# A change to a kernel

A Trainium2 kernel in raw Bass. Each change is traced through the code before it is run; then its result is given, and at the end why.

## The inputs

From the reference program:

~~~python
kernel_name = 'mk_gnn_preln_d4_gnn_r8_b7fc9b'
~~~

The reference program's inputs, by name, type and shape:

~~~text
x: float32 [384, 1024]
src: int32 [6144]
dst: int32 [6144]
edge_type_5: int32 [6144]
edge_weight: float32 [6144]
L0_gnn_edge_type_weights: float32 [4]
L0_gnn_wq: float32 [1024, 1024]
L0_gnn_bq: float32 [1024]
L0_gnn_wk: float32 [1024, 1024]
L0_gnn_bk: float32 [1024]
L0_gnn_wv: float32 [1024, 1024]
L0_gnn_bv: float32 [1024]
L0_gnn_wiq: float32 [1024, 1024]
L0_gnn_biq: float32 [1024]
L0_gnn_wik: float32 [1024, 1024]
L0_gnn_bik: float32 [1024]
L0_gnn_wiv: float32 [1024, 1024]
L0_gnn_biv: float32 [1024]
L0_gnn_wo: float32 [1024, 1024]
L0_gnn_bo: float32 [1024]
L1_gnn_W1: float32 [1024, 1500]
L1_gnn_b1: float32 [1500]
L1_gnn_W2: float32 [1500, 1024]
L1_gnn_b2: float32 [1024]
L2_gnn_W_self0: float32 [1024, 1024]
L2_gnn_W_neigh0: float32 [1024, 1024]
L2_gnn_b0: float32 [1024]
L2_gnn_W_self1: float32 [1024, 1024]
L2_gnn_W_neigh1: float32 [1024, 1024]
L2_gnn_b1: float32 [1024]
L3_gnn_bias: float32 [1024]
~~~

## The kernel

This version passes the check below. Parts that the changes do not touch are left out, as marked.

~~~python
from contextlib import ExitStack
import concourse.bass as bass
from concourse import mybir
ALU = mybir.AluOpType
ACT = mybir.ActivationFunctionType
F32 = mybir.dt.float32
F32R = mybir.dt.float32r
I32 = mybir.dt.int32
BF16 = mybir.dt.bfloat16
F16 = mybir.dt.float16
P = 128
BANK = 512
EPS = 1e-5
FAR = -3.0e37
# ... lines 15 to 18 left out
def gnn_stack(nc, x, src, dst, etype, eweight, etw, wq, bq, wk, bk, wv, bv, wiq, biq, wik, bik, wiv, biv,
              wo, bo, w1, b1, w2, b2, wself0, wneigh0, sb0, wself1, wneigh1, sb1, b3, out):
    N, F = x.shape
    NT, KT = N // P, F // P
    E = src.shape[0]
    G = E // P
    MID = w1.shape[1]
    MT = -(-MID // P)
    LASTM = MID - (MT - 1) * P
    H = 16
    D = F // H
# ... lines 30 to 36 stand in the diff
    GU = BANK // P
    U_DUPS = G // GU
    assert G * GROUP_BITS + LOWEST < 254 and E % P == 0 and N == NT * P and D == 64 and KT == 8
    with ExitStack() as ctx:
        def sb(name, shape, dt=F32):
            return ctx.enter_context(nc.sbuf_tensor(name, shape, dt))
        def sem(name):
            return ctx.enter_context(nc.semaphore(name))
        x_sb = sb("x_sb", [P, NT, F])
        tmp = sb("tmp", [P, NT * F])
# ... lines 47 to 53 left out
        mask = sb("mask", [P, NT, N])
# ... lines 55 to 61 left out
        prob_own = sb("prob_own", [P, NT * N])
        cells_own = sb("cells_own", [P, 4 * N])
# ... lines 64 to 70 left out
        ROWS = dict(q=0, iq=8, k=16, ik=24, v=32, iv=40, mid=48, s0=48 + MT)
        NB = ROWS["s0"] + KT
        bias_rows = sb("bias_rows", [NB, P])
        bias = sb("bias", [P, NB])
# ... lines 75 to 85 left out
        nmx = sb("nmx", [P, AHEAD * NT])
        rs = sb("rs", [P, AHEAD * NT])
        rinv = sb("rinv", [P, AHEAD * NT])
        ones32 = sb("ones32", [P, P])
        part = sb("part", [P, 1])
        ps = ctx.enter_context(nc.psum_tensor("ps", [P, 8, BANK], F32))
        cells = [nc.dram_tensor(f"cells{c}", [N * N + P, CELL], F32, kind="Internal") for c in range(CHAINS)]
        tmp_n = tmp[:, :].rearrange("p (t f) -> p t f", t=NT)
        tmp_t = tmp[:, :].rearrange("p (k n) -> p k n", n=N)
        a_t = [t[:, :].rearrange("p (k n) -> p k n", n=N) for t in (a_hi, a_lo)]
        v_n = [t[:, :].rearrange("p (t f) -> p t f", t=NT) for t in (a_hi, a_lo)]
        b_t = [t[:, :].rearrange("p (k n) -> p k n", n=N) for t in (b_hi, b_lo)]
        b_n = [t[:, :].rearrange("p (t f) -> p t f", t=NT) for t in (b_hi, b_lo)]
        c_n = [c_act[:, j * NT * F:(j + 1) * NT * F].rearrange("p (t f) -> p t f", t=NT) for j in range(2)]
        q2 = [c_act[:, j * NT * F:(j + 1) * NT * F].rearrange("p (k n) -> p k n", n=N) for j in range(2)]
        k2 = [d_act[:, j * NT * F:(j + 1) * NT * F].rearrange("p (k n) -> p k n", n=N) for j in range(2)]
# ... lines 102 to 108 stand in the diff
        mask_tmp = [tmp[:, 2 * CELL * N:2 * CELL * N + N], tmp[:, 2 * CELL * N + N:2 * CELL * N + 2 * N],
                    cells_own[:, CELL * N:CELL * N + N]]
        brow = mask[:, :, :].rearrange("p t n -> p (t n)")[:, 0:F]
        QUADS = 4
# ... lines 113 to 122 left out
        def prob(h, t, c=slice(0, N)):
            return prob_tiles[h % AHEAD][:, t * N + c.start:t * N + c.stop]
        def stat(buf, h, t=None):
            c = h % AHEAD * NT
            return buf[:, c:c + NT] if t is None else buf[:, c + t:c + t + 1]
# ... lines 128 to 140 left out
        def as32(ap):
            return ap.bitcast(F32)
        def landings(u):
            return 16 * (QUADS * U_W1 // SLOTS + (u - U_W1) // SLOTS + 1)
        LAYER_IN = [a_t, b_t, a_t, b_t, a_t, b_t, q2]
        LAYER_OUT = [b_t, q2, b_t, k2, b_t]
        BIAS_COL = [ROWS[r] for r in ("q", "iq", "k", "ik", "v")]
        CONSTS = 10
        PARTS = [(t, slice(c, c + BANK)) for c in range(0, F, BANK) for t in range(NT)]
        FIRST_BANKS = (4, 5, 0, 1, 2, 3, 6, 7)
        TAKE_AT = (2, 4, 7)
        PAIR = 2 * P
        PAIRS = KT // 2
# ... lines 154 to 157 left out
        LAST_TURN, LAST_OUT = (6, 0, 2), (7, 1, 3)
# ... lines 159 to 199 left out
        mask_ready = sem("mask_ready")
        wedge_ready = sem("wedge_ready")
# ... lines 202 to 222 left out
        sc_up = sem("sc_up")
        sc_read = sem("sc_read")
        exp_done = sem("exp_done")
        rinv_ready = sem("rinv_ready")
        p_ready = sem("p_ready")
        pt_up = sem("pt_up")
# ... lines 229 to 234 stand in the diff
        x1_ready = sem("x1_ready")
        x2_ready = sem("x2_ready")
        x3_ready = sem("x3_ready")
# ... lines 238 to 258 left out
        def _(sp_):
# ... lines 260 to 262 left out
            def load_turned(L, o, s):
# ... lines 264 to 267 left out
                for a in range(QUADS):
                    part_ = slice(a * QW, (a + 1) * QW)
# ... lines 270 to 335 left out
        def _(eng):
# ... lines 337 to 342 left out
            eng.tensor_scalar(outside[:, :], iota_i[:, 0:1], -1.0, float(N * N), ALU.mult, ALU.add).then_inc(consts, 1)
# ... lines 344 to 350 left out
            eng.memset(as32(blank), 0.0).then_inc(blank_up, 1)
            eng.wait_ge(blank_up, 1)
            for c in range(CHAINS):
                eng.wait_ge(landed[1 if c == 0 else 3], 16 * QUADS)
                eng.dma_start(cells[c][:, :].rearrange("(p r) a -> p (r a)", p=P), as32(blank)).then_inc(blanked[c], 16)
# ... lines 356 to 360 left out
            def add_row(n, row):
                for t in range(NT):
                    wait_normed(eng, n, t)
                    eng.dma_start(x_sb[:, t, :], row.partition_broadcast(P), accum_op=ALU.add).then_inc(xb_added, 16)
# ... lines 365 to 367 left out
            eng.tensor_tensor(sp[:, 1, :], sp[:, 3, :], sp[:, 1, :], ALU.subtract).then_inc(soft_step, 1)
            for g in range(G):
# ... lines 370 to 375 left out
                eng.indirect_dma_start(cells[c][:, :], bass.IndirectOffsetOnAxis(place[:, g:g + 1], 0), rows[:, g, :], None,
                                       bounds_check=N * N + P - 1, oob_is_err=True,
                                       compute_op=ALU.add).then_inc(added[c], 16)
            tables = [d[0:N * N, :].rearrange("(t p m) a -> t p (m a)", p=P, m=N) for d in cells]
            strips = [slice(j * CELL * P, (j + 1) * CELL * P) for j in range(STRIPS)]
            for tiles in ((0, 1), (2,)):
                for c in range(CHAINS):
                    eng.wait_ge(added[c], 16 * (G // CHAINS))
                    for t in tiles:
                        if c:
                            eng.wait_ge(cells_read[t], 16 * STRIPS * c)
                        for m in strips:
                            if c:
                                eng.dma_start(cells_in[t][:, m], tables[c][t][:, m],
                                              accum_op=ALU.add).then_inc(cells_read[t], 16)
# ... lines 391 to 393 left out
            for t in range(NT):
                away = mask[:, t, :]
                link(eng.tensor_scalar(away, iota[:, :], -float(t * P), part[:, 0:1], ALU.add, ALU.is_equal))
                link(eng.tensor_scalar(away, away, -1.0, -FAR, ALU.add, ALU.mult))
            eng.wait_ge(soft_step, 3)
            link(eng.tensor_tensor(sp[:, 3, :], sp[:, 3, :], sp[:, 2, :], ALU.add))
            link(eng.tensor_scalar(sp[:, 3, :], sp[:, 3, :], 1.0 / SCALE, None, ALU.mult))
            for t in range(NT):
                eng.wait_ge(cells_read[t], 16 * STRIPS * CHAINS)
                cell = cells_in[t].rearrange("p (m a) -> p m a", a=CELL)
                away, (t2, t3) = mask[:, t, :], mask_tmp[:2]
# ... lines 405 to 407 left out
                for c in range(1, ETYPES):
                    link(eng.tensor_scalar(t3, kind, float(c << 23), sp[:, 3, c - 1:c], ALU.is_equal, ALU.mult))
                    link(eng.tensor_tensor(t2, t2, t3, ALU.add))
                link(eng.tensor_scalar(t3, cell[:, :, 1], 0.0, None, ALU.is_equal))
                link(eng.tensor_tensor(away, away, t3, ALU.mult))
# ... lines 413 to 423 stand in the diff
                eng.tensor_tensor(d, as32(d), ident[:, :], ALU.add).then_inc(adj_ready, 1)
            add_row(1, b2)
            eng.wait_ge(h_up, HALF * NT)
            for t in range(NT):
                d = adj[:, t, t * P:(t + 1) * P]
                eng.tensor_tensor(d, as32(d), ident[:, :], ALU.subtract).then_inc(adj_ready, 1)
            add_row(2, sb1)
            eng.wait_ge(brow_in, 16)
            for t in range(NT):
                wait_normed(eng, 3, t)
                for c in (slice(0, N), slice(N, F)):
                    eng.tensor_tensor(x_sb[:, t, c], x_sb[:, t, c], brow[:, c], ALU.add).then_inc(xb_ready, 1)
        @block.scalar
        def _(eng):
            def hi_of_unit(u, s, slot_free=True):
                if isinstance(u, int) and u >= U_W1:
# ... lines 440 to 443 left out
                    eng.activation(d, r, ACT.Copy).then_inc(w_hi, 1)
                else:
# ... lines 446 to 448 left out
                    eng.activation(ring_hi[:, s, :], flipped(s), ACT.Copy).then_inc(w_hi, 1)
            def norms(n):
# ... lines 451 to 455 left out
                for t in range(NT):
# ... lines 457 to 460 left out
                    if t < NORM_ACT[n]:
                        eng.wait_ge(coef_up, n * NT + t + 1)
                        eng.activation(normed(n, t), x_cols(n, t), ACT.Identity, scale=rstd[:, t:t + 1],
                                       bias=nshift[:, t:t + 1]).then_inc(normed_act, 1)
            def first_tiles_hi(dst):
                for t in range(NT):
                    if t < NT - 1:
# ... lines 468 to 471 left out
                        eng.activation(tmp_n[:, t, :], x_sb[:, t, :], ACT.Identity, scale=rstd[:, t:t + 1],
                                       bias=nshift[:, t:t + 1]).then_inc(normed_act, 1)
# ... lines 474 to 498 left out
            eng.dma_start(bias_rows[ROWS["mid"]:ROWS["mid"] + MT - 1, :],
                          b1[0:full].rearrange("(k p) -> k p", p=P)).then_inc(bias_in, 16)
            r = ROWS["mid"] + MT - 1
# ... lines 502 to 508 left out
            eng.activation(bias[:, :], ps[:, 7, 0:NB], ACT.Copy).then_inc(small_read, 1)
            eng.wait_ge(turned_small, 2)
            eng.activation(idx[:, :, :], ps[:, 6, 0:5 * G].rearrange("p (a g) -> p a g", a=5), ACT.Copy)\
# ... lines 512 to 516 left out
            def degree_rows():
                eng.wait_ge(deg_rows_up, 1)
                for j, row in enumerate((row_isd, row_inv)):
                    eng.activation(row[:, :], ps[:, j, 0:N], ACT.Copy).then_inc(deg_rows, 1)
            def take_cells(t):
                eng.wait_ge(cells_read[t], 16 * STRIPS * CHAINS)
                cell = cells_in[t].rearrange("p (m a) -> p m a", a=CELL)
                eng.activation(adj[:, t, :], cell[:, :, 1], ACT.Copy).then_inc(adj_raw, 1)
                eng.activation(wedge[:, t, :], cell[:, :, 2], ACT.Copy).then_inc(wedge_ready, 1)
            def softplus_steps():
# ... lines 527 to 529 left out
                eng.activation(sp[:, 2, :], sp[:, 1, :], ACT.Ln, bias=1.0).then_inc(soft_step, 1)
            def turned_out(L, u, o, s):
                eng.wait_ge(w_used, u + 1)
                src_ = ps[:, 4 + s % 2:5 + s % 2, 0:N]
                row = bass.ds(o + BIAS_COL[L], 1)
                eng.activation(LAYER_OUT[L][0][:, bass.ds(o, 1), :], src_, ACT.Identity,
                               bias=bias[:, row]).then_inc(acc_hi, 1)
            def v_out_hi(i, t):
                if t < NT - 1:
                    eng.wait_ge(v_up, i * (NT - 1) + t + 1)
# ... lines 540 to 570 stand in the diff
                    for c in range(CHAINS):
                        eng.wait_ge(blanked[c], 16)
                if L == 0:
                    for o in range(KT):
                        hi_of_unit(o + 2, (o + 2) % SLOTS)
                        turned_out(L, o, o, o % SLOTS)
                elif L == 4:
# ... lines 578 to 583 left out
                elif L < 5:
# ... lines 585 to 588 left out
                else:
                    for i in range(PAIRS):
                        for j in range(2):
                            hi_of_unit(L * KT + 2 * i + 2 + j, (2 * i + 2 + j) % SLOTS)
                        if L == 6 and i == PAIRS - 1:
                            degree_rows()
                        if L == 5:
                            for t in range(NT):
                                v_out_hi(i, t)
# ... lines 598 to 606 stand in the diff
                    eng.wait_ge(m_lo, n - SLOTS + 1)
                b = ROWS["mid"] + o if n < MT else ROWS["s0"] + o
                t = tmp_t[0:rows, n % SLOTS, :]
                eng.activation(t, ps[0:rows, 4 + n % 2, 0:N], ACT.Relu, bias=bias[0:rows, b:b + 1]).then_inc(m_r, 1)
                eng.wait_ge(m_r, n + 1)
                eng.activation(dst[0][0:rows, o, :], t, ACT.Copy).then_inc(m_hi, 1)
            def aggregated_hi(n, dst):
                for k in range(KT):
                    eng.wait_ge(g_m, n + k + 1)
                    eng.activation(dst[0][:, k, :], tmp_t[:, k, :], ACT.Copy).then_inc(g_hi, 1)
# ... lines 617 to 625 left out
            def rows_hi(n, u_last, dst, scaled):
                for half in range(HALF):
                    for t in range(NT):
# ... lines 629 to 635 left out
                        eng.activation(d, q, ACT.Copy, scale=scale).then_inc(z_hi, 1)
# ... lines 637 to 640 left out
            aggregated_hi(KT, b_t)
            for o in range(KT):
                hi_of_unit(U_S0 + 2 * o + 2, (2 * o + 2) % SLOTS)
                relu_tile(MT + o, o, U_S0 + 2 * o + 1, k2)
                hi_of_unit(U_S0 + 2 * o + 3, (2 * o + 3) % SLOTS)
            eng.wait_ge(wedge_turned, NT)
            for k in range(NT):
                eng.activation(b_t[0][:, k, :], wedge[:, k, :], ACT.Copy).then_inc(wedge_hi, 1)
# ... lines 649 to 653 left out
            for t in range(NT):
# ... lines 655 to 657 left out
                if t < NORM_ACT[3]:
                    eng.wait_ge(coef_up, n + 1)
                    eng.activation(tmp_n[:, t, 0:N], x_sb[:, t, 0:N], ACT.Identity, scale=rstd[:, t:t + 1],
                                   bias=nshift[:, t:t + 1]).then_inc(normed_act, 1)
# ... lines 662 to 664 left out
        def _(eng):
# ... lines 666 to 677 left out
            def lo_of_unit(u, s):
                eng.wait_ge(w_hi, u + 1)
                if isinstance(u, int) and u >= U_W1:
                    d, r, h = (unit_part(u, b) for b in (ring_lo, raw, ring_hi))
                    eng.tensor_tensor(d, r, as32(h), ALU.subtract).then_inc(w_lo, 1)
# ... lines 683 to 708 left out
            def first_tile_lo(t, dst):
                for half in range(HALF):
                    c = slice(half * BANK, (half + 1) * BANK)
                    eng.wait_ge(n_hi, t * HALF + half + 1)
                    eng.scalar_tensor_tensor(dst[1][:, t, c], tmp_n[:, t, c], 0.0, as32(dst[0][:, t, c]), ALU.max,
                                             ALU.subtract).then_inc(n_lo, 1)
            def turn_lo(n, tiles, dst):
                banks = TURN_BANKS[n // KT]
                for k in tiles:
                    eng.wait_ge(t_hi, n + k + 1)
                    eng.scalar_tensor_tensor(dst[1][:, k, :], ps[:, banks[k % len(banks)], 0:N], 0.0, as32(dst[0][:, k, :]),
                                             ALU.max, ALU.subtract).then_inc(t_lo, 1)
# ... lines 721 to 739 left out
            eng.scalar_tensor_tensor(stage[:, 4 * P:5 * P], stage[:, 0:P], float(N), stage[:, P:2 * P],
                                     ALU.mult, ALU.add).then_inc(ids_flat, 1)
            def codes():
# ... lines 743 to 747 left out
                link(eng.tensor_tensor(c0, et, c0, ALU.add))
                link(eng.tensor_scalar(c1, iota[:, 0:G], float(GROUP_BITS), float(LOWEST), ALU.mult, ALU.add))
                link(eng.tensor_tensor(c0, c0, c1, ALU.add))
# ... lines 751 to 753 left out
                link(eng.tensor_tensor(w_left[:, :], w, shares[:, :, 1], ALU.subtract))
                link(eng.tensor_copy(shares[:, :, 2], w_left[:, :]))
                link(eng.tensor_tensor(w_left[:, :], w_left[:, :], shares[:, :, 2], ALU.subtract))
# ... lines 757 to 764 left out
            def fill_rows(u):
                g4 = slice(GU * u, GU * (u + 1))
                eng.wait_ge(keys_read, GU * (u + 1))
                link(eng.tensor_scalar(last_of[:, :], alike[:, g4], 1.0, None, ALU.is_equal))
                link(eng.scalar_tensor_tensor(moved[:, :], idx[:, 4, g4], outside[:, 0:1], last_of[:, :], ALU.subtract,
                                              ALU.mult))
                eng.tensor_scalar(place[:, g4], moved[:, :], outside[:, 0:1], None, ALU.add)
# ... lines 772 to 774 left out
                eng.tensor_reduce(rows[:, g4, 2], sums[:, :, 1:4], mybir.AxisListType.X, ALU.add).then_inc(rows_up, 1)
            def degrees():
                eng.wait_ge(deg_up, 1)
                dcol = ps[:, 7, 0:2 * NT].rearrange("p (t a) -> p t a", a=2)[:, :, 0]
                link(eng.tensor_scalar(col_isd[:, 0:NT], dcol, 1.0, None, ALU.add))
                eng.reciprocal(col_isd[:, 0:NT], col_isd[:, 0:NT]).then_inc(isd_sq, 1)
                link(eng.tensor_scalar(col_inv[:, 0:NT], dcol, 1.0, None, ALU.max))
                eng.reciprocal(col_inv[:, 0:NT], col_inv[:, 0:NT]).then_inc(deg_read, 1)
# ... lines 783 to 786 left out
            def turned_out(L, u, o, s):
                eng.wait_ge(acc_hi, u + 1)
                hi, lo = (LAYER_OUT[L][j][:, bass.ds(o, 1), :] for j in range(2))
# ... lines 790 to 829 stand in the diff
                        flip(u + 3, (u + 3) % SLOTS, 16 * QUADS * ((u + 3) // SLOTS + 1))
                        lo_of_unit(u + 2, (u + 2) % SLOTS)
                        turned_out(L, u, o, o % SLOTS)
# ... lines 833 to 838 left out
                elif L == 4:
# ... lines 840 to 846 left out
                elif L < 5:
# ... lines 848 to 853 left out
                else:
                    for i in range(PAIRS):
# ... lines 856 to 862 left out
                        if L == 5 and i == PAIRS - 2:
                            v = 6 * KT + 1
                            flip(v, v % SLOTS, 16 * QUADS * (v // SLOTS + 1), False)
                        for t in range(NT):
# ... lines 867 to 883 stand in the diff
                                else:
                                    eng.wait_ge(w_used, L * KT + 2 * i + 2)
                                if i == 0 and t == 0:
                                    eng.wait_ge(xb_added, 16 * NT)
                                eng.tensor_tensor(x_sb[:, t, c], pair_out(i, t), x_sb[:, t, c],
                                                  ALU.add).then_inc(x1_ready, 1)
                                eng.wait_ge(x1_ready, i * NT + t + 1)
                                part_stats(t, i, PAIR)
                                if i == PAIRS - 1:
                                    variance(t, NT * HALF + i * NT + t + 1, PAIRS)
# ... lines 894 to 903 left out
            def aggregated_lo(n, row, dst):
                eng.wait_ge(n_lo, (n // KT + 1) * len(PARTS))
                for k in range(KT + 1):
                    if k < KT:
                        eng.wait_ge(g_up, n + k + 1)
                        bank = FIRST_BANKS[k] if n == 0 else 6 + k % 2
                        eng.tensor_tensor(tmp_t[:, k, :], ps[:, bank, 0:N], row[:, :], ALU.mult).then_inc(g_m, 1)
                    if k:
                        eng.wait_ge(g_hi, n + k)
                        eng.tensor_tensor(dst[1][:, k - 1, :], tmp_t[:, k - 1, :], as32(dst[0][:, k - 1, :]),
                                          ALU.subtract).then_inc(g_lo, 1)
            def relu_lo(n, o, dst, rows=P):
                eng.wait_ge(m_hi, n + 1)
                eng.tensor_tensor(dst[1][0:rows, o, :], tmp_t[0:rows, n % SLOTS, :], as32(dst[0][0:rows, o, :]),
                                  ALU.subtract).then_inc(m_lo, 1)
# ... lines 919 to 930 left out
            def rows_lo(n, dst, scaled):
                for half in range(HALF):
                    for t in range(NT):
# ... lines 934 to 937 left out
                        if scaled:
                            last = eng.scalar_tensor_tensor(lo, q, col_isd[:, t:t + 1], as32(hi), ALU.mult,
                                                            ALU.subtract)
                        else:
                            last = eng.tensor_tensor(lo, q, as32(hi), ALU.subtract)
                        last.then_inc(z_lo, 1)
            def take_aggregated(b, blocks, half, t, col, ready):
                eng.wait_ge(h_up, blocks + b + 1)
                xs = x_sb[:, t, half * BANK:(half + 1) * BANK]
                eng.scalar_tensor_tensor(xs, ps[:, 6 + b % 2, :], col[:, t:t + 1], xs, ALU.mult,
                                         ALU.add).then_inc(ready, 1)
# ... lines 949 to 1022 left out
        def _(eng):
            def mm3(out_, l, r, first, last):
                eng.matmul(out_, l[0], r[0], start=first, stop=False)
                eng.matmul(out_, l[1], r[0], start=False, stop=False)
                return eng.matmul(out_, l[0], r[1], start=False, stop=last)
            eng.wait_ge(consts, 3)
            def turn(n, tiles, norm):
                banks = TURN_BANKS[n // KT]
                for k in range(tiles):
                    if k >= len(banks):
                        eng.wait_ge(t_lo, n + k - len(banks) + 1)
                    for t in range(NT):
                        if k == 0:
                            wait_normed(eng, norm, t)
                        tr = eng.transpose(ps[:, banks[k % len(banks)], t * P:(t + 1) * P], tmp_n[:, t, k * P:(k + 1) * P],
                                           ident[:, :])
                    tr.then_inc(t_up, 1)
            turn(0, KT, 0)
            def small():
# ... lines 1042 to 1044 left out
                for j in range(5):
                    tr = eng.transpose(ps[:, 6, j * G:(j + 1) * G], stage[:, j * P:(j + 1) * P], ident[0:G, 0:G])
                tr.then_inc(turned_small, 1)
                eng.wait_ge(small_read, 2)
            def keys(u):
                if u >= 2:
                    eng.wait_ge(rows_up, u - 1)
                for j in range(GU):
                    g = GU * u + j
                    tr = eng.transpose(ps[:, 6 + u % 2, j * P:(j + 1) * P],
                                       idx[:, 4, g:g + 1].to_broadcast([P, P]), ident[:, :])
                tr.then_inc(keys_up, 1)
            def shares_of(u):
                eng.wait_ge(keys_read, GU * (u + 1))
                for j in range(GU):
                    mm = eng.matmul(ps[:, 6 + u % 2, 4 * j:4 * j + 4], same_key[:, u % 2, j, :],
                                    shares[:, GU * u + j, :], start=True, stop=True)
                mm.then_inc(shares_up, 1)
            def degrees():
                eng.wait_ge(adj_raw, NT)
                for t in range(NT):
                    for s in range(NT):
                        mm = eng.matmul(ps[:, 7, 2 * t:2 * t + 2], adj[:, s, t * P:(t + 1) * P],
                                        ones[:, 0:2], start=s == 0, stop=s == NT - 1)
                mm.then_inc(deg_up, 1)
            def degree_rows():
                eng.wait_ge(deg_ready, 1)
                eng.wait_ge(deg_read, 1)
                for j, col in enumerate((col_isd, col_inv)):
                    for t in range(NT):
                        tr = eng.transpose(ps[:, j, t * P:(t + 1) * P], col[:, t:t + 1].to_broadcast([P, P]),
                                           ident[:, :])
                tr.then_inc(deg_rows_up, 1)
            def turn_wedge():
                eng.wait_ge(wedge_ready, NT)
                for k in range(NT):
                    for t in range(NT):
                        tr = eng.transpose(ps[:, k, t * P:(t + 1) * P], wedge[:, t, k * P:(k + 1) * P], ident[:, :])
                tr.then_inc(wedge_up, 1)
            def ring(s, k, m=P):
                return [b[:, s, k * P:k * P + m] for b in (ring_hi, ring_lo)]
            def turned_unit(L, u, s, bank_free=True, x_split=False):
# ... lines 1087 to 1091 left out
                for k in range(KT):
                    if k == KT - 1 and L in (1, 3, 5):
                        eng.wait_ge(acc_free, L * KT)
                    if x_split:
# ... lines 1096 to 1108 stand in the diff
                        eng.wait_ge(pt_lo, (h - 1) * NT + j + 1)
# ... lines 1110 to 1125 stand in the diff
                eng.wait_ge(w_lo, u + 2)
                if i == 0:
# ... lines 1128 to 1134 stand in the diff
                        eng.wait_ge(deg_read, 1)
                        eng.wait_ge(isd_sq, 1)
                    if i * NT + t >= 4:
# ... lines 1138 to 1144 stand in the diff
                        mm.then_inc(v_up if L == 5 else y_up, 1)
                    else:
                        mm.then_inc(w_used, 2)
                    if L == 5 and i == 0 and t == 1:
                        degrees()
# ... lines 1150 to 1156 stand in the diff
                        u = L * KT + o
                        turned_unit(L, u, u % SLOTS, u >= 2, u == 0)
                        if u == 0:
                            small()
# ... lines 1161 to 1164 left out
                elif L == 4:
                    for o in range(KT):
                        turned_unit(L, L * KT + o, o % SLOTS)
                elif L < 5:
# ... lines 1169 to 1171 left out
                else:
                    for i in range(PAIRS):
                        if L == 6 and i == PAIRS - 1:
                            eng.wait_ge(w_lo, U_W1)
                            degree_rows()
# ... lines 1177 to 1189 stand in the diff
                        eng.wait_ge(n_lo, parts + NT * (k // (KT // HALF) + 1))
                    if k >= 2:
                        eng.wait_ge(g_m, n + k - 1)
                    for s in range(NT):
                        for j in range(2):
                            mm = eng.matmul(ps[:, 6 + k % 2, 0:N], act[j][:, s, k * P:(k + 1) * P], adj[:, s, :],
                                            start=s == 0 and j == 0, stop=s == NT - 1 and j == 1)
                    mm.then_inc(g_up, 1)
            def aggregate_first(act):
                for s in range(NT):
                    for k in range(KT):
                        bank = FIRST_BANKS[k]
                        if k % (KT // HALF) == 0:
                            eng.wait_ge(n_lo, s * HALF + k // (KT // HALF) + 1)
                        if s == 0 and bank == 0:
                            eng.wait_ge(deg_rows, 2)
                        if s == 0 and bank >= 4:
                            eng.wait_ge(x1_ready, NT * PAIRS - 7 + bank)
                        for j in range(2):
                            mm = eng.matmul(ps[:, bank, 0:N], act[j][:, s, k * P:(k + 1) * P], adj[:, s, :],
                                            start=s == 0 and j == 0, stop=s == NT - 1 and j == 1)
                        if s == NT - 1:
                            mm.then_inc(g_up, 1)
            def first_units(act):
                eng.wait_ge(w_lo, U_W1 + 2)
                for k in range(KT):
                    eng.wait_ge(g_lo, k + 1)
                    for n in range(2):
                        if n == 1 and k == 0:
                            eng.wait_ge(g_m, 2)
                        mm = mm3(ps[:, 4 + n, 0:N], ring((U_W1 + n) % SLOTS, k), [b[:, k, :] for b in act], k == 0,
                                 k == KT - 1)
                        if k == KT - 1:
                            mm.then_inc(w_used, 1)
            def relu_unit(n, u, act, first, last, m=P, counts=None):
# ... lines 1225 to 1228 left out
                for k in range(KT):
                    if counts is not None:
                        eng.wait_ge(counts[0], counts[1] + k + 1)
                    mm = mm3(ps[0:m, 4 + n % 2, 0:N], ring(s, k, m), [b[:, k, :] for b in act],
                             first and k == 0, last and k == KT - 1)
                mm.then_inc(w_used, 1)
            def rows_layer(act, u0, tiles, lastrows, ready, up, bank_free):
                for k in range(tiles):
# ... lines 1237 to 1240 left out
                    for half in range(HALF):
                        for t in range(NT):
                            if k == 0:
                                bank_free(half * NT + t)
                            mm = mm3(ps[:, 2 * t + half, :], [a[0:r, k, t * P:(t + 1) * P] for a in act],
                                     [b[0:r, u % SLOTS, half * BANK:(half + 1) * BANK] for b in (ring_hi, ring_lo)],
                                     k == 0, k == tiles - 1)
                            if half * NT + t == HALF * NT - 1:
                                mm.then_inc(w_used, 1)
                            elif k == tiles - 1:
                                mm.then_inc(up, 1)
            def aggregate_rows(b, half, t, act, done):
                if b >= 2:
                    eng.wait_ge(done, b - 1)
                for s in range(NT):
                    for j in range(2):
                        mm = eng.matmul(ps[:, 6 + b % 2, :], adj[:, s, t * P:(t + 1) * P],
                                        act[j][:, s, half * BANK:(half + 1) * BANK],
                                        start=s == 0 and j == 0, stop=s == NT - 1 and j == 1)
                mm.then_inc(h_up, 1)
# ... lines 1261 to 1296 left out
            for k in range(RESIDENT):
                u = U_S1 + k
                eng.wait_ge(w_lo, u + 1)
                for half in range(HALF):
                    for t in range(NT):
                        if k == 0:
                            eng.wait_ge(z_lo, HALF * NT + half * NT + t + 1)
                        mm = mm3(ps[:, 2 * t + half, :], [a[:, k, t * P:(t + 1) * P] for a in k2],
# ... lines 1305 to 1310 left out
            def self_block(t, half):
                for k in range(RESIDENT, KT):
                    u = U_S1 + k
                    eng.wait_ge(w_lo, u + 1)
                    mm = mm3(ps[:, 2 * t + half, :], [a[:, k, t * P:(t + 1) * P] for a in k2],
# ... lines 1316 to 1318 left out
            def turn_last(t):
# ... lines 1320 to 1324 left out
                for k in range(NT):
                    tr = eng.transpose(ps[:, LAST_TURN[t], k * P:(k + 1) * P], tmp_n[:, t, k * P:(k + 1) * P],
                                       ident[:, :])
                tr.then_inc(t_up, 1)
            def last_layer(t):
                eng.wait_ge(t_lo, 2 * KT + t + 1)
                for k in range(NT):
                    mm = mm3(ps[:, LAST_OUT[t], 0:N], [a[:, k, t * P:(t + 1) * P] for a in a_t],
# ... lines 1333 to 1363 left out
    shape = arrays["in_x_dram"].shape
# ... lines 1365 to 1368 left out
~~~

## The check

Each version is built for the chip and then run in the instruction-level simulator with its race detector on. The run must end, and the outputs must be finite and agree with the reference within bounds. A version can fail by a data race, a semaphore race, a deadlock, NaN or inf, wrong values, a read of memory that it has not written, or a refusal by the build. The simulator fills memory that was never written with NaN and refuses most reads of bytes that still belong to an earlier tile.

## Change 1, to the kernel above

~~~diff
--- before.py
+++ after.py
@@ -30,7 +30,7 @@
     SCALE = float(D) ** -0.5
     HALF = F // BANK
     SLOTS = 4
-    AHEAD = 3
+    AHEAD = 4
     CELL = 3
     CHAINS = 3
     STRIPS = N // P
@@ -102,7 +102,9 @@
         m_t = [t[:, 0:MT * N].rearrange("p (k n) -> p k n", n=N) for t in (c_act, d_act)]
         stage_i = mask[0:G, :, :].rearrange("p t n -> p (t n)").bitcast(I32)
         stage = wedge[0:G, :, :].rearrange("p t n -> p (t n)")
-        prob_tiles = [tmp[:, j * NT * N:(j + 1) * NT * N] for j in range(2)] + [prob_own[:, :]]
+        prob_tiles = [tmp[:, j * NT * N:(j + 1) * NT * N] for j in range(2)] \
+            + [prob_own[:, :], cells_own[:, 0:NT * N]]
+        heads_out = [tmp[:, (2 * NT + j) * N:(2 * NT + j + 1) * N] for j in range(2)]
         code = [wedge[:, 2, P + j * G:P + (j + 1) * G] for j in range(2)]
         blank = d_act[:, 0:(N * N + P) // P * CELL]
         cells_in = [tmp[:, 0:CELL * N], tmp[:, CELL * N:2 * CELL * N], cells_own[:, 0:CELL * N]]
@@ -229,6 +231,9 @@
         pt_hi = sem("pt_hi")
         pt_lo = sem("pt_lo")
         pv_up = sem("pv_up")
+        o_sum = sem("o_sum")
+        end_hi = sem("end_hi")
+        end_lo = sem("end_lo")
         o_hi = sem("o_hi")
         o_lo = sem("o_lo")
         y_up = sem("y_up")
@@ -413,11 +418,29 @@
                 eng.tensor_tensor(away, away, t2, ALU.add).then_inc(mask_ready, 1)
                 eng.wait_ge(mask_ready, t + 1)
             add_row(0, bo)
-            for h in range(H):
+            def scale_probs(h):
                 for t in range(NT):
                     eng.wait_ge(rinv_ready, h + 1)
                     eng.tensor_scalar(prob(h, t), prob(h, t), stat(rinv, h, t), 1.0, ALU.mult,
                                       ALU.mult).then_inc(p_ready, 1)
+            def heads_hi(g):
+                eng.wait_ge(o_sum, 2 * g + 2)
+                eng.tensor_copy(q2[0][:, g, :], heads_out[g % 2]).then_inc(o_hi, 1)
+            def heads_lo(g):
+                eng.wait_ge(o_hi, g + 1)
+                eng.tensor_tensor(q2[1][:, g, :], heads_out[g % 2], as32(q2[0][:, g, :]),
+                                  ALU.subtract).then_inc(o_lo, 1)
+            scale_probs(0)
+            scale_probs(1)
+            for g in range(H // 2 - 1):
+                scale_probs(2 * g + 2)
+                if g:
+                    heads_hi(g - 1)
+                scale_probs(2 * g + 3)
+                if g:
+                    heads_lo(g - 1)
+            heads_hi(H // 2 - 2)
+            heads_lo(H // 2 - 2)
             eng.wait_ge(deg_up, 1)
             for t in range(NT):
                 d = adj[:, t, t * P:(t + 1) * P]
@@ -540,31 +563,28 @@
                 else:
                     eng.wait_ge(w_used, 5 * KT + 2 * i + 2)
                 eng.activation(v_n[0][:, t, i * PAIR:(i + 1) * PAIR], pair_out(i, t), ACT.Copy).then_inc(v_hi, 1)
-            def exps(h):
-                for t in range(NT):
-                    eng.wait_ge(sc_read, h * NT + t + 1)
+            def exp_of(h, t):
+                if h < H:
+                    eng.wait_ge(sc_read, 2 * (NT * (h // 2) + t) + h % 2 + 1)
                     eng.activation(prob(h, t), prob(h, t), ACT.Exp, bias=stat(nmx, h, t), scale=-1.0,
                                    accum_out=stat(rs, h, t)).then_inc(exp_done, 1)
-            def probs_hi(h, par):
+            def probs_hi(h):
                 for j in range(NT):
                     eng.wait_ge(pt_up, h * NT + j + 1)
-                    eng.activation(b_t[0][:, par * NT + j, :], ps[:, 3 + j, 0:N], ACT.Copy).then_inc(pt_hi, 1)
-            def heads_hi(h, pair, par):
-                r = slice(D * par, D * par + D)
-                eng.wait_ge(pv_up, h + 1)
-                b = ROWS["iv"] + pair
-                eng.activation(q2[0][r, bass.ds(pair, 1), :], ps[r, 6 + par:7 + par, 0:N],
-                               ACT.Identity, bias=bias[r, b:b + 1]).then_inc(o_hi, 1)
+                    eng.activation(b_t[0][:, h % 2 * NT + j, :], ps[:, 4 + j, 0:N], ACT.Copy).then_inc(pt_hi, 1)
             for L in range(len(TURNED)):
                 if L == 6:
-                    for h in range(H):
-                        if h:
-                            heads_hi(h - 1, (h - 1) // 2, (h - 1) % 2)
-                        if h + 1 < H:
-                            probs_hi(h + 1, (h + 1) % 2)
-                        if h + AHEAD < H:
-                            exps(h + AHEAD)
-                    heads_hi(H - 1, (H - 1) // 2, (H - 1) % 2)
+                    for g in range(H // 2):
+                        exp_of(2 * g + 2, 0)
+                        exp_of(2 * g + 2, 1)
+                        probs_hi(2 * g)
+                        exp_of(2 * g + 2, 2)
+                        exp_of(2 * g + 3, 0)
+                        exp_of(2 * g + 3, 1)
+                        probs_hi(2 * g + 1)
+                        exp_of(2 * g + 3, 2)
+                    eng.wait_ge(o_sum, H)
+                    eng.activation(q2[0][:, H // 2 - 1, :], heads_out[(H // 2 - 1) % 2], ACT.Copy).then_inc(end_hi, 1)
                 if L == 2:
                     softplus_steps()
                 if L == 3:
@@ -598,9 +618,8 @@
                                 if i == 0 and t == 2:
                                     isd_roots()
                                 if i == PAIRS - 1:
-                                    if t == NT - 1:
-                                        probs_hi(0, 0)
-                                    exps(t)
+                                    for h, s in (((0, 0), (0, 1)), ((0, 2), (1, 0), (1, 1), (1, 2)), ())[t]:
+                                        exp_of(h, s)
             def relu_tile(n, o, u, dst, rows=P):
                 eng.wait_ge(w_used, u + 1)
                 if n >= SLOTS:
@@ -790,40 +809,47 @@
                 src_ = ps[:, 4 + s % 2:5 + s % 2, 0:N]
                 eng.scalar_tensor_tensor(lo, src_, bias[:, bass.ds(o + BIAS_COL[L], 1)], as32(hi), ALU.add,
                                          ALU.subtract).then_inc(acc_free, 1)
-            def mask_scores(h):
-                for t in range(NT):
-                    eng.wait_ge(sc_up, h * NT + t + 1)
-                    eng.tensor_tensor_reduce(prob(h, t), ps[:, t, 0:N], mask[:, t, :], -SCALE, -FAR, ALU.add, ALU.min,
-                                             stat(nmx, h, t)).then_inc(sc_read, 1)
+            def mask_block(g, t):
+                if g < H // 2:
+                    for p in range(2):
+                        h, bank = 2 * g + p, 2 * ((NT * g + t) % 2) + p
+                        eng.wait_ge(sc_up, 2 * (NT * g + t) + p + 1)
+                        eng.tensor_tensor_reduce(prob(h, t), ps[:, bank, 0:N], mask[:, t, :], -SCALE, -FAR, ALU.add,
+                                                 ALU.min, stat(nmx, h, t)).then_inc(sc_read, 1)
             def row_sums(h):
-                eng.wait_ge(exp_done, h * NT + NT)
-                eng.reciprocal(stat(rinv, h), stat(rs, h)).then_inc(rinv_ready, 1)
-            def probs_lo(h, par):
+                if h < H:
+                    eng.wait_ge(exp_done, h * NT + NT)
+                    eng.reciprocal(stat(rinv, h), stat(rs, h)).then_inc(rinv_ready, 1)
+            def probs_lo(h):
                 for j in range(NT):
                     eng.wait_ge(pt_hi, h * NT + j + 1)
-                    eng.tensor_tensor(b_t[1][:, par * NT + j, :], ps[:, 3 + j, 0:N],
-                                      as32(b_t[0][:, par * NT + j, :]), ALU.subtract).then_inc(pt_lo, 1)
-            def heads_lo(h, pair, par):
-                r = slice(D * par, D * par + D)
-                eng.wait_ge(o_hi, h + 1)
-                b = ROWS["iv"] + pair
-                eng.scalar_tensor_tensor(q2[1][r, bass.ds(pair, 1), :], ps[r, 6 + par:7 + par, 0:N],
-                                         bias[r, b:b + 1], as32(q2[0][r, bass.ds(pair, 1), :]), ALU.add,
-                                         ALU.subtract).then_inc(o_lo, 1)
+                    eng.tensor_tensor(b_t[1][:, h % 2 * NT + j, :], ps[:, 4 + j, 0:N],
+                                      as32(b_t[0][:, h % 2 * NT + j, :]), ALU.subtract).then_inc(pt_lo, 1)
+            def head_sum(h):
+                g, r = h // 2, slice(h % 2 * D, h % 2 * D + D)
+                eng.wait_ge(pv_up, h + 1)
+                if g >= 2:
+                    eng.wait_ge(o_lo, g - 1)
+                b = ROWS["iv"] + g
+                eng.tensor_scalar(heads_out[g % 2][r, :], ps[r, 7, 0:N], bias[r, b:b + 1], None,
+                                  ALU.add).then_inc(o_sum, 1)
             for L in range(len(TURNED)):
                 if L == 6:
-                    row_sums(1)
-                    probs_lo(0, 0)
-                    for h in range(H):
-                        if h + 2 < H:
-                            row_sums(h + 2)
-                        if h + AHEAD < H:
-                            mask_scores(h + AHEAD)
-                        if h:
-                            heads_lo(h - 1, (h - 1) // 2, (h - 1) % 2)
-                        if h + 1 < H:
-                            probs_lo(h + 1, (h + 1) % 2)
-                    heads_lo(H - 1, (H - 1) // 2, (H - 1) % 2)
+                    for g in range(H // 2):
+                        probs_lo(2 * g)
+                        row_sums(2 * g + 2)
+                        if g:
+                            head_sum(2 * g - 1)
+                        mask_block(g + 2, 0)
+                        probs_lo(2 * g + 1)
+                        row_sums(2 * g + 3)
+                        mask_block(g + 2, 1)
+                        head_sum(2 * g)
+                        mask_block(g + 2, 2)
+                    head_sum(H - 1)
+                    eng.wait_ge(end_hi, 1)
+                    eng.tensor_tensor(q2[1][:, H // 2 - 1, :], heads_out[(H // 2 - 1) % 2],
+                                      as32(q2[0][:, H // 2 - 1, :]), ALU.subtract).then_inc(end_lo, 1)
                 if L < 2:
                     for o in range(KT):
                         u = L * KT + o
@@ -867,17 +893,25 @@
                             c = slice(i * PAIR, (i + 1) * PAIR)
                             if L == 5:
                                 eng.wait_ge(v_hi, i * NT + t + 1)
+                                if i == PAIRS - 1:
+                                    if t == 0:
+                                        eng.wait_ge(mask_ready, NT)
+                                        eng.wait_ge(wedge_ready, NT)
+                                        mask_block(0, 0)
+                                        mask_block(0, 1)
+                                    elif t == 1:
+                                        mask_block(0, 2)
+                                        row_sums(0)
+                                        mask_block(1, 0)
+                                    else:
+                                        row_sums(1)
                                 eng.tensor_tensor(v_n[1][:, t, c], pair_out(i, t), as32(v_n[0][:, t, c]),
                                                   ALU.subtract).then_inc(v_lo, 1)
                                 if i == 0 and t == 1:
                                     degrees()
-                                if i == PAIRS - 1:
-                                    if t == 0:
-                                        eng.wait_ge(mask_ready, NT)
-                                        eng.wait_ge(wedge_ready, NT)
-                                    mask_scores(t)
-                                    if t == 1:
-                                        row_sums(0)
+                                if i == PAIRS - 1 and t == NT - 1:
+                                    mask_block(1, 1)
+                                    mask_block(1, 2)
                             else:
                                 if t < NT - 1:
                                     eng.wait_ge(y_up, i * (NT - 1) + t + 1)
@@ -1096,13 +1130,18 @@
                         eng.wait_ge(t_lo, k + 1)
                     mm = mm3(ps[:, 4 + s % 2, 0:N], ring(s, k), [b[:, k, :] for b in LAYER_IN[L]], k == 0, k == KT - 1)
                 mm.then_inc(w_used, 1)
-            def scores(h):
-                r = slice(D * (h % 2), D * (h % 2) + D)
-                for t in range(NT):
-                    if h >= 1:
-                        eng.wait_ge(sc_read, (h - 1) * NT + t + 1)
-                    mm3(ps[:, t, 0:N], [q[r, h // 2, t * P:(t + 1) * P] for q in q2], [k[r, h // 2, :] for k in k2],
-                        True, True).then_inc(sc_up, 1)
+            def score_block(g, t):
+                if g < H // 2:
+                    n = NT * g + t
+                    if n >= 2:
+                        eng.wait_ge(sc_read, 2 * (n - 1))
+                    for j, (a, b) in enumerate(((0, 0), (1, 0), (0, 1))):
+                        for p in range(2):
+                            r = slice(D * p, D * p + D)
+                            mm = eng.matmul(ps[:, 2 * (n % 2) + p, 0:N], q2[a][r, g, t * P:(t + 1) * P],
+                                            k2[b][r, g, :], start=j == 0, stop=j == 2)
+                            if j == 2:
+                                mm.then_inc(sc_up, 1)
             def turn_probs(h):
                 for j in range(NT):
                     if h >= 1:
@@ -1110,16 +1149,16 @@
                     for t in range(NT):
                         if j == 0:
                             eng.wait_ge(p_ready, h * NT + t + 1)
-                        tr = eng.transpose(ps[:, 3 + j, t * P:(t + 1) * P], prob(h, t, slice(j * P, (j + 1) * P)),
+                        tr = eng.transpose(ps[:, 4 + j, t * P:(t + 1) * P], prob(h, t, slice(j * P, (j + 1) * P)),
                                            ident[:, :])
                     tr.then_inc(pt_up, 1)
-            def attend(h, par):
-                if h >= 2:
-                    eng.wait_ge(o_lo, h - 1)
+            def attend(h):
+                if h:
+                    eng.wait_ge(o_sum, h)
                 for j in range(NT):
                     eng.wait_ge(pt_lo, h * NT + j + 1)
-                    mm = mm3(ps[:, 6 + par, 0:N], [v[:, j, (h // 2) * P:(h // 2 + 1) * P] for v in v_n],
-                             [q[:, par * NT + j, :] for q in b_t], j == 0, j == NT - 1)
+                    mm = mm3(ps[:, 7, 0:N], [v[:, j, (h // 2) * P:(h // 2 + 1) * P] for v in v_n],
+                             [q[:, h % 2 * NT + j, :] for q in b_t], j == 0, j == NT - 1)
                 mm.then_inc(pv_up, 1)
             def pair(L, i):
                 u = L * KT + 2 * i
@@ -1128,7 +1167,7 @@
                     if L == 5:
                         eng.wait_ge(acc_free, L * KT)
                     else:
-                        eng.wait_ge(o_lo, H - 2)
+                        eng.wait_ge(o_lo, H // 2 - 1)
                 s = u % SLOTS
                 for t in range(NT):
                     if L == 5 and i * NT + t == 3:
@@ -1138,7 +1177,7 @@
                         eng.wait_ge(v_lo if L == 5 else x1_ready, i * NT + t - 3)
                     for k in range(KT):
                         if L == 6 and i == 0 and t == 0 and k == KT - 1:
-                            eng.wait_ge(o_lo, H)
+                            eng.wait_ge(end_lo, 1)
                         mm = mm3(pair_out(i, t), [b[:, k, t * P:(t + 1) * P] for b in LAYER_IN[L]],
                                  [b[:, s:s + 2, k * P:(k + 1) * P] for b in (ring_hi, ring_lo)], k == 0, k == KT - 1)
                     if t < NT - 1:
@@ -1150,7 +1189,8 @@
                     if L == 5 and i == PAIRS - 1:
                         if t == 0:
                             eng.wait_ge(w_lo, u + 4)
-                        scores(t)
+                        for g, n in (((0, 0), (0, 1)), ((0, 2), (1, 0)), ((1, 1), (1, 2)))[t]:
+                            score_block(g, n)
             for L in range(len(TURNED)):
                 if L < 2:
                     for o in range(KT):
@@ -1177,13 +1217,16 @@
                         pair(L, i)
                 if L == 5:
                     eng.wait_ge(v_lo, PAIRS * NT)
-                    turn_probs(0)
-                    for h in range(H):
-                        if h + AHEAD < H:
-                            scores(h + AHEAD)
-                        if h + 1 < H:
-                            turn_probs(h + 1)
-                        attend(h, h % 2)
+                    for g in range(H // 2):
+                        turn_probs(2 * g)
+                        score_block(g + 2, 0)
+                        if g:
+                            attend(2 * g - 1)
+                        turn_probs(2 * g + 1)
+                        score_block(g + 2, 1)
+                        attend(2 * g)
+                        score_block(g + 2, 2)
+                    attend(H - 1)
             def aggregate(n, act, parts):
                 for k in range(KT):
                     if k % (KT // HALF) == 0:
~~~

### Trace

1. Hunks in order.
- `AHEAD` goes 3→4: prob tiles and the `nmx`, `rs`, `rinv` columns now go by `h % 4`.
- `prob_tiles` gains `cells_own[:, 0:NT*N]`; `heads_out` is two N-wide pieces of `tmp`.
- New semaphores are `o_sum`, `end_hi`, `end_lo`.
- Gpsimd: `scale_probs`, `heads_hi`, `heads_lo` on `heads_out` and `q2`.
- Scalar: `exp_of`, `probs_hi` on banks 4+j, and a final `end_hi` copy.
- Scalar in L=5: exps are spread over t.
- Vector: `mask_block` on banks 0–3, `probs_lo` on banks 4–6, `head_sum` on bank 7, and a new L=6 order.
- Vector in L=5: mask blocks and row sums are interleaved with `v_lo`.
- Tensor: `score_block`, with both heads of a pair in banks 2*(n%2)+p; `turn_probs` on banks 4–6; `attend` on bank 7.
- Tensor: `pair` now waits on `o_lo` 7 and `end_lo` 1; the L=5 and main loops are reordered.

2. Sizes. `stage` and `stat` use with NT = STRIPS = 3 gives N = 384, and F = 1024. `tmp` has 3072 = 8N columns. Prob tiles 0 and 1 take 0:6N and `heads_out` takes 6N:8N, so they are disjoint. `cells_own` is 4N wide and tile 3 takes 0:3N. Growth is nine columns or so of statistics, so no space question arises.

3. Do the new aliases collide with the mask build? Head 3 is first written by `mask_block(1, 0)`, after Vector's `wait_ge(mask_ready, NT)` and `wait_ge(wedge_ready, NT)`. The last gpsimd access to `mask_tmp` and cell data precedes `mask_ready` 3, and the last scalar read of cells carries `wedge_ready` 3, with the adj copy ahead of it. Both waits cover tile 3 and `heads_out`.

4. Score banks. Block n = 3g+t uses banks 0,1 for even n and 2,3 for odd n. For n ≥ 2 the wait is `sc_read` ≥ 2(n-1). At n=2 that is 2, both reads of block 0; at n=5 it is 8, blocks 0–3; at n=23 it is 44, blocks 0–21. The two heads use contraction rows 0:64 and 64:128, two row tiles. The Trainium skill, on PSUM, forbids different row tiles in one bank at a time; here p selects a different bank, and each bank has its own start at j==0. `sc_up` is raised in p order, and the tensor engine page says matmuls complete in program order. The score banks close.

5. Deadlock in L=5, last pair? Tensor: blocks 0,1; then 2,3; then 4,5, between the three t groups. Vector: masks 0,1, `v_lo`; mask 2, `row_sums(0)`, mask 3, `v_lo`; `row_sums(1)`, `v_lo`; masks 4,5. Block 3 needs `sc_read` 4, available from masks 0,1. `row_sums(0)` needs `exp_done` 3: Scalar's exps (0,0),(0,1),(0,2) need `sc_read` 1, 3, 5, the last from mask 2 just before. `row_sums(1)` needs 6: exp (1,2) needs `sc_read` 6, met. Block 5 needs 8, given by mask 3. No cycle there.

6. L=6, g=0. Scalar: exp(2,0) needs `sc_read` 7, exp(2,1) needs 9, then `probs_hi(0)`, exp(2,2), exp(3,0), exp(3,1), `probs_hi(1)`, exp(3,2). Vector: `probs_lo(0)`, `row_sums(2)` (9 exps), `mask_block(2,0)`, `probs_lo(1)`, `row_sums(3)` (12), `mask_block(2,1)`, `head_sum(0)`, `mask_block(2,2)`. Tensor: `turn_probs(0)`, `score_block(2,0)` needing `sc_read` 10, `turn_probs(1)`, `score_block(2,1)` needing 12, `attend(0)`, `score_block(2,2)` needing 14. Each is available, 14 being supplied by `mask_block(2,0)`. The first trip moves.

7. Middle and last trips of the head sums. `head_sum(4)` waits `o_lo` 1. Gpsimd gives it after `scale_probs(5)`, which needs `row_sums(5)`, in Vector's g=1 and so earlier. `heads_hi(0)` needs `o_sum` 2, from `head_sum(1)` in g=1. `head_sum(14)` needs `o_lo` 6, issued after `scale_probs(15)`, whose row sum is in g=6. Finally `o_lo` reaches 7 and `end_lo` 1, just what `pair` waits for. Nothing waits on itself.

8. Banks 4–7. Transposes start after `v_lo` 12, so V outputs have been read. `turn_probs(h)` waits `pt_lo` per bank. `attend(h)` waits `o_sum` h before reusing bank 7. L=6's pair follows `pt_lo` 48, and `end_lo` implies `o_sum` 16. Closed by those waits.

9. `b_t` slots and `q2`. `probs_hi(h)` overwrites the half read by `attend(h-2)`; its `pt_up` wait follows that attend in Tensor's order for both parities. `heads_hi(g)` overwrites q for pair g only after `o_sum` 2g+2, well after all scores of pair g. `head_sum` waits `o_lo` g-1 before reusing `heads_out[g%2]`. All are ordered.

10. Are prob tiles free when the mask block writes them? `mask_block(g + 2, 0)` writes t=0 of heads 2g+4 and 2g+5, i.e. the tiles of heads 2g and 2g+1. At g=0, head 4 lands on tile 0: Tensor's `turn_probs(0)` precedes `score_block(2,0)`, and `sc_up` 13 orders the write after it. Head 5 lands on tile 1, `tmp[:, 3N:4N]`, last holding head 1. Its wait is `sc_up` 14, from `score_block(2,0)`.

11. Who still reads head 1? Tensor's order is `turn_probs(0)`, `score_block(2, 0)`, then `turn_probs(1)`. So `sc_up` 14 precedes the transposes of `prob(1, 0, ...)`. Could another Vector wait close this? Before `mask_block(2,0)` Vector waited `pt_hi` up to 3 in `probs_lo(0)` and `exp_done` 9 in `row_sums(2)`; neither comes from head 1's transposes. `probs_lo(1)`, which would imply `pt_up` 6, comes after the mask block. In Tensor the `sc_read` 10 wait concerns earlier mask blocks only.

12. The gpsimd side is open too. `scale_probs(1)` rewrites `prob(1, 0)` in place and raises `p_ready`, which only `turn_probs(1)` awaits; Vector has no wait implying it at that point. Head 1's exps are covered by `exp_done` 6, but scaling and transposing are not.

13. Does this repeat? At g=1, `mask_block(3,0)` writes head 7 over head 3. Vector has waited `pv_up` 2 in `head_sum(1)`, from `attend(1)`, which Tensor issues before `turn_probs(3)`. It is still open. At g=5, head 15 over head 11 is the same. At g=6 and 7 the guard `g < H // 2` stops the block. The t=1 and t=2 blocks come after `turn_probs(2g+1)` in Tensor's order and are safe. If the write wins, wrong probabilities follow, but the unordered pair exists regardless.

14. Weighing. Bank reuse, counts and the final handover hold. The fault is the odd head's t=0 prob slice: Vector's write for head 5 against Tensor's transpose reads and gpsimd's scaling of head 1, with no semaphore path. No stall precedes it, and wrong values would only be its consequence. The forecast is that the race detector reports a data race on `tmp` in the first trip of the head loop.

Verdict before the run: it fails with a data race (chance of passing: 4 in 100).

### Result

The version failed with a data race.

~~~text
RaceCondition: Single-core race (core 0)
WRITE(tmp) without proper synchronization with prior op READ(tmp) which is PE instruction #1435, but this WRITE is only synchronized with PE instructions through #1434.
Prior Instruction I-5139 :  PE Matmult wait:S[p_ready]>=4 out=[dt.float32@ps_set+2048:[[4096, 128], [1, 128]]] in=[dt.float32@ident_set:[[128, 128], [1, 128]], dt.float32@tmp_set+1152:[[3072, 128], [1, 128]]] start_tensor_calc=True stop_tensor_calc=True is_transpose=True tile_size=(128, 128) tile_position=(0, 0) 
Current Instruction I-2927 : DVE TENSOR_TENSOR_REDUCE_ADD_MIN wait:S[sc_up]>=14 out=[dt.float32@tmp_set+1152:[[3072, 128], [1, 384]], dt.float32@nmx_set+3:[[12, 128], [1, 1]]] in=[dt.float32@ps_set+512:[[4096, 128], [1, 384]], dt.float32@mask_set:[[1152, 128], [1, 384]], 30000000000000000000000000000000000000, -0.125] isa_opcode=174 verify=True op_name=TENSOR_TENSOR_REDUCE_ADD_MIN rd1_en=True subdim=0 shape=CustomDveShape.TTSS imm2=0.0 row=1 perf_max=0 stateful=False 
~~~

## Trying a fix

Step 11 found this fault: the Vector write waiting `sc_up` 14 is head 5's first block on `tmp_set+1152`, and PE #1435 (`p_ready` 4) is head 1's transpose, issued afterwards. The repair must place `turn_probs(2 * g + 1)` before `score_block(g + 2, 0)`.

~~~diff
--- before.py
+++ after.py
@@ -1220,8 +1220,8 @@
                     for g in range(H // 2):
                         turn_probs(2 * g)
-                        score_block(g + 2, 0)
                         if g:
                             attend(2 * g - 1)
                         turn_probs(2 * g + 1)
+                        score_block(g + 2, 0)
                         score_block(g + 2, 1)
                         attend(2 * g)
~~~

Each `sc_up` count awaited by `mask_block(g + 2, 0)` now follows both heads' transposes, and those follow the scaling through `p_ready`. The order of increments and all counts stay. The new wait could close a cycle, but `turn_probs(2 * g + 1)` needs only `probs_lo(2 * g)` and an earlier row sum, and `attend(2 * g - 1)` an earlier head sum. A second race, hidden so far in left-out lines or the handover, is the remaining risk; passing is likely. Chance of passing: 87 in 100.

The patched version passed the check.

The run confirms that the moved call removes the reported race and that the loops still end with values within bounds; the patched version was not run on a chip. The patch cures the fault. It gives up issuing `score_block(g + 2, 0)` ahead of `attend(2 * g - 1)` and `turn_probs(2 * g + 1)`, for the even head too. "must place" is too strong: another semaphore wait would do. "The new wait" is inexact: the patch adds no wait, only a new order in Tensor's queue. "needs only" is incomplete: `scale_probs(2 * g + 1)`, which raises the awaited `p_ready`, stands in Gpsimd's queue behind `heads_hi(g - 2)` where g is at least 2. That call waits for `o_sum` 2g-2, which Vector raises in the trip before, so no cycle follows.

## Why change 1 failed

The rule, from the message and the code, is that a write into a reused tile must be ordered behind the last read by the tile's previous owner. The original loop kept it through PE order: with `AHEAD = 3`, `scores(h + AHEAD)` reused the tile of head h, whose `turn_probs` had been issued already.

The results on a chip could be wrong too (not run): the overview page says engines are ordered only through semaphores, so Vector can overwrite probabilities not yet scaled or transposed.

The trace in hindsight. Steps 10 and 11 decided it, and the result confirms their pair. Step 12's gpsimd access and step 13's repeats for the odd heads 7 to 15 follow from the code, but the run stopped before showing them; the patched version orders both, since the score matmuls now follow transposes that waited for `p_ready`. The pass also bears out steps 4 to 9 on banks, waits and handover, within this check and with the first score block moved. Step 2 inferred N and NT; the message's 3072, 384 and 12 fit them. Step 3 leaned partly on left-out mask lines.

To carry over. When a ring of buffers is deepened and work is reordered in pairs, check for each slot's rewrite that some wait ahead of it is met only after the last reader of the slot's previous owner has finished, for the odd member of the pair as well as the even one.
